# DLRM tower: a seventh table looked up by one-hot matmul, float32r two-part tables, a four-slot one-hot ring, regrouped gathers and a re-ordered pipeline

A Trainium2 kernel in raw Bass, reviewed for correctness before it was run.

## The reference

~~~python
import numpy as np
import jax
import jax.numpy as jnp
def _softmax(x, axis=-1):
    return jax.nn.softmax(x, axis=axis)
def _gelu(x):
    return jax.nn.gelu(x, approximate=True)
def _silu(x):
    return jax.nn.silu(x)
def _sigmoid(x):
    return jax.nn.sigmoid(x)
def _layernorm(x, axis=-1, eps=1e-05):
    m = jnp.mean(x, axis=axis, keepdims=True)
    v = jnp.var(x, axis=axis, keepdims=True)
    return (x - m) / jnp.sqrt(v + eps)
def _scatter_add(tgt, idx, src, axis=0):
    return tgt.at[idx].add(src)
def _segment_sum(src, seg, n):
    return jax.ops.segment_sum(src, seg, n)
kernel_name = 'mk_dlrm_tower_d1_rec_r8_ae0b7b'
def setup_inputs(seed: int=0):
    np.random.seed(seed)
    _w = jnp.asarray
    def _rec_inputs():
        import jax
        import jax.numpy as jnp
        _tk = jax.random.key(seed)
        dense_ctx = jax.random.normal(jax.random.fold_in(_tk, 190), (2048, 16), jnp.float32)
        ids = jnp.stack([jax.random.randint(jax.random.fold_in(_tk, 200 + f), (2048,), 0, v, jnp.int32) for f, v in enumerate([1250, 1000, 1250, 1250, 1000, 125000, 1000, 1250, 1000, 1250, 1250, 1250, 1000, 1250, 1250, 12500, 12500, 1000, 1250, 1250, 1250, 1250, 1250, 12500, 12500, 12500, 1250])], axis=1)
        tbl_0 = 0.05 * jax.random.normal(jax.random.fold_in(_tk, 500 + 0), (1250, 128), jnp.float32)
        tbl_1 = 0.05 * jax.random.normal(jax.random.fold_in(_tk, 500 + 1), (1000, 128), jnp.float32)
        tbl_2 = 0.05 * jax.random.normal(jax.random.fold_in(_tk, 500 + 2), (1250, 128), jnp.float32)
        tbl_3 = 0.05 * jax.random.normal(jax.random.fold_in(_tk, 500 + 3), (1250, 128), jnp.float32)
        tbl_4 = 0.05 * jax.random.normal(jax.random.fold_in(_tk, 500 + 4), (1000, 128), jnp.float32)
        tbl_5 = 0.05 * jax.random.normal(jax.random.fold_in(_tk, 500 + 5), (125000, 128), jnp.float32)
        tbl_6 = 0.05 * jax.random.normal(jax.random.fold_in(_tk, 500 + 6), (1000, 128), jnp.float32)
        tbl_7 = 0.05 * jax.random.normal(jax.random.fold_in(_tk, 500 + 7), (1250, 128), jnp.float32)
        tbl_8 = 0.05 * jax.random.normal(jax.random.fold_in(_tk, 500 + 8), (1000, 128), jnp.float32)
        tbl_9 = 0.05 * jax.random.normal(jax.random.fold_in(_tk, 500 + 9), (1250, 128), jnp.float32)
        tbl_10 = 0.05 * jax.random.normal(jax.random.fold_in(_tk, 500 + 10), (1250, 128), jnp.float32)
        tbl_11 = 0.05 * jax.random.normal(jax.random.fold_in(_tk, 500 + 11), (1250, 128), jnp.float32)
        tbl_12 = 0.05 * jax.random.normal(jax.random.fold_in(_tk, 500 + 12), (1000, 128), jnp.float32)
        tbl_13 = 0.05 * jax.random.normal(jax.random.fold_in(_tk, 500 + 13), (1250, 128), jnp.float32)
        tbl_14 = 0.05 * jax.random.normal(jax.random.fold_in(_tk, 500 + 14), (1250, 128), jnp.float32)
        tbl_15 = 0.05 * jax.random.normal(jax.random.fold_in(_tk, 500 + 15), (12500, 128), jnp.float32)
        tbl_16 = 0.05 * jax.random.normal(jax.random.fold_in(_tk, 500 + 16), (12500, 128), jnp.float32)
        tbl_17 = 0.05 * jax.random.normal(jax.random.fold_in(_tk, 500 + 17), (1000, 128), jnp.float32)
        tbl_18 = 0.05 * jax.random.normal(jax.random.fold_in(_tk, 500 + 18), (1250, 128), jnp.float32)
        tbl_19 = 0.05 * jax.random.normal(jax.random.fold_in(_tk, 500 + 19), (1250, 128), jnp.float32)
        tbl_20 = 0.05 * jax.random.normal(jax.random.fold_in(_tk, 500 + 20), (1250, 128), jnp.float32)
        tbl_21 = 0.05 * jax.random.normal(jax.random.fold_in(_tk, 500 + 21), (1250, 128), jnp.float32)
        tbl_22 = 0.05 * jax.random.normal(jax.random.fold_in(_tk, 500 + 22), (1250, 128), jnp.float32)
        tbl_23 = 0.05 * jax.random.normal(jax.random.fold_in(_tk, 500 + 23), (12500, 128), jnp.float32)
        tbl_24 = 0.05 * jax.random.normal(jax.random.fold_in(_tk, 500 + 24), (12500, 128), jnp.float32)
        tbl_25 = 0.05 * jax.random.normal(jax.random.fold_in(_tk, 500 + 25), (12500, 128), jnp.float32)
        tbl_26 = 0.05 * jax.random.normal(jax.random.fold_in(_tk, 500 + 26), (1250, 128), jnp.float32)
        _rk = jax.random.fold_in(_tk, 7)
        W_top1 = 0.0521996 * jax.random.normal(jax.random.fold_in(_tk, 801), (367, 512), jnp.float32)
        W_top2 = 0.0441942 * jax.random.normal(jax.random.fold_in(_tk, 802), (512, 256), jnp.float32)
        W_top3 = 0.0625 * jax.random.normal(jax.random.fold_in(_tk, 803), (256, 1), jnp.float32)
        b_top1 = jnp.zeros((512,), jnp.float32)
        b_top2 = jnp.zeros((256,), jnp.float32)
        return (dense_ctx, ids, tbl_0, tbl_1, tbl_2, tbl_3, tbl_4, tbl_5, tbl_6, tbl_7, tbl_8, tbl_9, tbl_10, tbl_11, tbl_12, tbl_13, tbl_14, tbl_15, tbl_16, tbl_17, tbl_18, tbl_19, tbl_20, tbl_21, tbl_22, tbl_23, tbl_24, tbl_25, tbl_26, W_top1, b_top1, W_top2, b_top2, W_top3)
    dense_ctx, ids, tbl_0, tbl_1, tbl_2, tbl_3, tbl_4, tbl_5, tbl_6, tbl_7, tbl_8, tbl_9, tbl_10, tbl_11, tbl_12, tbl_13, tbl_14, tbl_15, tbl_16, tbl_17, tbl_18, tbl_19, tbl_20, tbl_21, tbl_22, tbl_23, tbl_24, tbl_25, tbl_26, W_top1, b_top1, W_top2, b_top2, W_top3 = _rec_inputs()
    def _L0_rec_setup():
        import jax, jax.numpy as jnp
        import numpy as np
        NUM_FEATURES = 27
        EMBED_DIM = 128
        BATCH = 4096
        key = jax.random.key(seed)
        inputs = jax.random.normal(key, (BATCH, NUM_FEATURES, EMBED_DIM), dtype=jnp.float32)
        return {'inputs': inputs}
    _L0_rec_all = _L0_rec_setup()
    _L0_rec_in = {k: v for k, v in _L0_rec_all.items() if k in ()}
    del _L0_rec_all
    return {'dense_ctx': dense_ctx, 'ids': ids, 'tbl_0': tbl_0, 'tbl_1': tbl_1, 'tbl_2': tbl_2, 'tbl_3': tbl_3, 'tbl_4': tbl_4, 'tbl_5': tbl_5, 'tbl_6': tbl_6, 'tbl_7': tbl_7, 'tbl_8': tbl_8, 'tbl_9': tbl_9, 'tbl_10': tbl_10, 'tbl_11': tbl_11, 'tbl_12': tbl_12, 'tbl_13': tbl_13, 'tbl_14': tbl_14, 'tbl_15': tbl_15, 'tbl_16': tbl_16, 'tbl_17': tbl_17, 'tbl_18': tbl_18, 'tbl_19': tbl_19, 'tbl_20': tbl_20, 'tbl_21': tbl_21, 'tbl_22': tbl_22, 'tbl_23': tbl_23, 'tbl_24': tbl_24, 'tbl_25': tbl_25, 'tbl_26': tbl_26, 'W_top1': W_top1, 'b_top1': b_top1, 'W_top2': W_top2, 'b_top2': b_top2, 'W_top3': W_top3}
def reference(dense_ctx, ids, tbl_0, tbl_1, tbl_2, tbl_3, tbl_4, tbl_5, tbl_6, tbl_7, tbl_8, tbl_9, tbl_10, tbl_11, tbl_12, tbl_13, tbl_14, tbl_15, tbl_16, tbl_17, tbl_18, tbl_19, tbl_20, tbl_21, tbl_22, tbl_23, tbl_24, tbl_25, tbl_26, W_top1, b_top1, W_top2, b_top2, W_top3):
    import jax
    import jax.numpy as jnp
    def _L0_rec_ref(inputs):
        import jax, jax.numpy as jnp
        import numpy as np
        NUM_FEATURES = 27
        EMBED_DIM = 128
        BATCH = 4096
        interactions = jnp.einsum('bnd,bmd->bnm', inputs, inputs)
        n = inputs.shape[1]
        i, j = jnp.triu_indices(n, k=1)
        return interactions[:, i, j]
    e = jnp.stack([tbl_0[ids[:, 0]], tbl_1[ids[:, 1]], tbl_2[ids[:, 2]], tbl_3[ids[:, 3]], tbl_4[ids[:, 4]], tbl_5[ids[:, 5]], tbl_6[ids[:, 6]], tbl_7[ids[:, 7]], tbl_8[ids[:, 8]], tbl_9[ids[:, 9]], tbl_10[ids[:, 10]], tbl_11[ids[:, 11]], tbl_12[ids[:, 12]], tbl_13[ids[:, 13]], tbl_14[ids[:, 14]], tbl_15[ids[:, 15]], tbl_16[ids[:, 16]], tbl_17[ids[:, 17]], tbl_18[ids[:, 18]], tbl_19[ids[:, 19]], tbl_20[ids[:, 20]], tbl_21[ids[:, 21]], tbl_22[ids[:, 22]], tbl_23[ids[:, 23]], tbl_24[ids[:, 24]], tbl_25[ids[:, 25]], tbl_26[ids[:, 26]]], axis=1)
    z = _L0_rec_ref(e)
    z = z.reshape(z.shape[0], -1)
    h = jnp.concatenate([z, dense_ctx], axis=1)
    h = jnp.maximum(h @ W_top1 + b_top1, 0.0)
    h = jnp.maximum(h @ W_top2 + b_top2, 0.0)
    y = h @ W_top3
    return y
_drawn_inputs = setup_inputs
def setup_inputs(seed=0):
    import zlib
    import numpy as np
    out = dict(_drawn_inputs(seed))
    spreads = {'b_top1': (0.0, 0.1), 'b_top2': (0.0, 0.1)}
    factors = {}
    for name, (base, spread) in spreads.items():
        noise = np.random.default_rng([zlib.crc32(name.encode()), seed]).standard_normal(out[name].shape)
        drawn = base * np.exp(spread * noise) if base else spread * noise
        out[name] = jnp.asarray(drawn.astype(out[name].dtype))
    for name, factor in factors.items():
        out[name] = (out[name] * factor).astype(out[name].dtype)
    return out
~~~

## The kernel before

This version passed the check below.

~~~python
import numpy as np
import concourse.bass as bass
from concourse import mybir
from contextlib import ExitStack
P = 128
BATCH, NF, D, ND = 2048, 27, 128, 16
ROWS = [1250, 1000, 1250, 1250, 1000, 125000, 1000, 1250, 1000, 1250, 1250, 1250, 1000, 1250, 1250,
        12500, 12500, 1000, 1250, 1250, 1250, 1250, 1250, 12500, 12500, 12500, 1250]
H1, H2 = 512, 256
NOH = 6
ONEHOT = sorted(range(NF), key=lambda f: ROWS[f])[:NOH]
GATHER = [f for f in range(NF) if f not in ONEHOT]
ORDER = GATHER + ONEHOT
NG = len(GATHER)
KR = 125
KT = [ROWS[f] // KR for f in ONEHOT]
PARTS = 3
PAIR = 2 * P
NPAIR = BATCH // PAIR
FG = 3
TG = NG // FG
GATHERED = 16 * FG
FP = 32
GS = P // 4
GB = 4
NGB = GS // GB
HALF = (NF - 1) // 2
NZ = NF * HALF
ZROW = NF + HALF
NIN = NZ + ND
KC = -(-NIN // P)
LAST = NIN - (KC - 1) * P
def first_layer_rows():
    i, j = np.triu_indices(NF, k=1)
    number = {(int(a), int(b)): n for n, (a, b) in enumerate(zip(i, j))}
    rows = []
    for a in range(NF):
        for k in range(1, HALF + 1):
            x, y = ORDER[a], ORDER[(a + k) % NF]
            rows.append(number[min(x, y), max(x, y)])
    return rows + list(range(NZ, NIN))
def wait(eng, sem, value):
    if not isinstance(value, int) or value > 0:
        eng.wait_ge(sem, value)
def dlrm_tower(nc, ids, ids_t, dense, tables, w1, b1, w2, b2, w3, out):
    fp32, bf16, fp16, i32 = mybir.dt.float32, mybir.dt.bfloat16, mybir.dt.float16, mybir.dt.int32
    ALU, ACT = mybir.AluOpType, mybir.ActivationFunctionType
    ctx = ExitStack()
    with ctx:
        def sb(name, shape, dt):
            return ctx.enter_context(nc.sbuf_tensor(name, shape, dt))
        def sem(name):
            return ctx.enter_context(nc.semaphore(name))
        rows = [sb(f"rows{s}", [P, NG, D], fp32) for s in range(2)]
        emb = sb("emb", [P, 2 * P * FP], fp32)
        emb_g = emb[:, :].rearrange("p (s g q f) -> p s g q f", s=2, g=GS, q=4)
        emb_w = emb[:, :].rearrange("p (s g q f) -> p s f q g", s=2, g=GS, q=4)
        raw = [sb(f"raw{s}", [KR, max(KT), D], fp32) for s in range(2)]
        tab = [sb(f"tab{f}", [KR, PARTS, KT[f], D], bf16) for f in range(NOH)]
        onehot = [sb(f"onehot{f}", [KR, KT[f], PAIR], bf16) for f in range(NOH)]
        idx = [sb(f"idx{s}", [P, NF], i32) for s in range(2)]
        idb = sb("idb", [KR, NOH, PAIR], i32)
        idh = sb("idh", [KR, NOH, PAIR], fp16)
        rown_i = sb("rown_i", [KR, sum(sorted(set(KT)))], i32)
        rown = sb("rown", [KR, sum(sorted(set(KT)))], fp32)
        ident = sb("ident", [P, P], fp32)
        gram = [sb(f"gram{s}", [P, GS, NF], fp32) for s in range(2)]
        zrow = sb("zrow", [P, NF, ZROW], fp32)
        zin = [sb(f"zin{s}", [P, KC * P], fp32) for s in range(2)]
        h0 = sb("h0", [P, KC, PAIR], fp32)
        h1 = sb("h1", [P, H1 // P, PAIR], fp32)
        h2 = sb("h2", [P, H2 // P, PAIR], fp32)
        ysb = sb("ysb", [1, BATCH], fp32)
        w1s = sb("w1s", [P, KC, H1], fp32)
        w2s = sb("w2s", [P, H1 // P, H2], fp32)
        w3s = sb("w3s", [P, H2 // P], fp32)
        b1s = sb("b1s", [P, H1 // P], fp32)
        b2s = sb("b2s", [P, H2 // P], fp32)
        def bank(name):
            return ctx.enter_context(nc.psum_tensor(name, [P, 512], fp32))
        tb = [bank(f"tb{i}") for i in range(2)]
        gb = [bank(f"gb{i}") for i in range(2)]
        xb = [bank(f"xb{i}") for i in range(2)]
        mb = [bank(f"mb{i}") for i in range(2)]
        s_ident = sem("identity_built")
        s_rowi = sem("row_numbers_built")
        s_rown = sem("row_numbers_cast")
        s_zero = sem("pads_zeroed")
        s_idx = [sem(f"ids_loaded{s}") for s in range(2)]
        s_idb = sem("onehot_ids_loaded")
        s_idh = sem("onehot_ids_cast")
        s_free = sem("rows_free")
        s_oh = sem("onehot_made")
        s_raw = [sem(f"table_loaded{s}") for s in range(2)]
        s_hi = sem("table_high")
        s_rest = sem("table_rest")
        s_mid = sem("table_mid")
        s_tab = sem("table_split")
        s_wts = sem("weights_loaded")
        s_rows = [[sem(f"gathered{s}_{g}") for g in range(TG)] for s in range(2)]
        s_t, s_tf = sem("transposed"), sem("transposed_copied")
        s_g = sem("gram_done")
        s_gf = [sem(f"gram_copied{i}") for i in range(2)]
        s_x = [sem(f"x_done{i}") for i in range(2)]
        s_xf = [sem(f"x_copied{i}") for i in range(2)]
        s_m, s_mf = sem("layer_done"), sem("layer_copied")
        s_zt, s_zd, s_z = sem("products_turned"), sem("products_repeated"), sem("inputs_packed")
        s_dense = [sem(f"dense_loaded{s}") for s in range(2)]
        s_out = sem("out_stored")
        X = [0, 0, 1, 0, 1, 0]
        def x_onehot(p, f):
            return p * 4 + [1, 2, 1, 3, 2, 4][f]
        def x1_inputs(p, s):
            return p * 4 + 3 + s
        tcol = {t: sum(x for x in sorted(set(KT)) if x < t) for t in set(KT)}
        block = ctx.enter_context(nc.Block())
        @block.sync
        def _(sp):
            def load_ids(p, s):
                sp.dma_start(idx[s][:, :], ids[bass.ds((p * 2 + s) * P, P), :]).then_inc(s_idx[s], 16)
            def load_onehot_ids(p):
                src = ids_t[:, bass.ds(p * PAIR, PAIR)].rearrange("(o f) b -> o f b", o=1).to_broadcast([KR, NOH, PAIR])
                sp.dma_start(idb[:, :, :], src).then_inc(s_idb, 16)
            def load_dense(p, s):
                wait(sp, s_x[1], x1_inputs(p - 1, s))
                sp.dma_start(zin[s][:, NZ:NIN], dense[bass.ds((p * 2 + s) * P, P), :]).then_inc(s_dense[s], 16)
            def step(p, last):
                load_dense(p, 0)
                if not last:
                    sp.wait_ge(s_idh, p + 1)
                    load_onehot_ids(p + 1)
                    for g in range(TG):
                        sp.wait_ge(s_rows[0][g], (p + 1) * GATHERED)
                    load_ids(p + 1, 0)
                load_dense(p, 1)
                if not last:
                    for g in range(TG):
                        sp.wait_ge(s_rows[1][g], (p + 1) * GATHERED)
                    load_ids(p + 1, 1)
            load_ids(0, 0)
            load_ids(0, 1)
            load_onehot_ids(0)
            for f in range(NOH):
                if f >= 2:
                    sp.wait_ge(s_tab, f - 1)
                src = tables[ONEHOT[f]].rearrange("(p t) d -> p t d", t=KT[f])
                sp.dma_start(raw[f % 2][:, 0:KT[f], :], src).then_inc(s_raw[f % 2], 16)
            sp.dma_start(w1s[:, 0:KC - 1, :], w1[0:(KC - 1) * P, :].rearrange("(c p) n -> p c n", p=P)).then_inc(s_wts, 16)
            sp.dma_start(w1s[0:LAST, KC - 1, :], w1[(KC - 1) * P:NIN, :]).then_inc(s_wts, 16)
            sp.dma_start(w2s[:, :, :], w2.rearrange("(c p) n -> p c n", p=P)).then_inc(s_wts, 16)
            sp.dma_start(w3s[:, :], w3).then_inc(s_wts, 16)
            sp.dma_start(b1s[:, :], b1).then_inc(s_wts, 16)
            sp.dma_start(b2s[:, :], b2).then_inc(s_wts, 16)
            step(0, False)
            with sp.Fori(1, NPAIR - 1) as p:
                step(p, False)
            step(NPAIR - 1, True)
            sp.wait_ge(s_mf, 4 * NPAIR)
            sp.dma_start(out.rearrange("b o -> o b"), ysb[:, :]).then_inc(s_out, 16)
            sp.wait_ge(s_out, 16)
        @block.gpsimd
        def _(pool):
            def gather(p, s):
                pool.wait_ge(s_idx[s], p * 16 + 16)
                for g in range(TG):
                    wait(pool, s_t, (p - 1) * 2 * TG + s * TG + g + 1)
                    pool.sem_inc(s_free, 1)
                    for j in range(FG * g, FG * g + FG):
                        f = GATHER[j]
                        pool.indirect_dma_start(
                            out=rows[s][:, j, :], out_offset=None, in_=tables[f][:, :],
                            in_offset=bass.IndirectOffsetOnAxis(ap=idx[s][:, f:f + 1], axis=0),
                        ).then_inc(s_rows[s][g], 16)
            for t in sorted(set(KT)):
                pool.iota(rown_i[:, tcol[t]:tcol[t] + t], pattern=[[1, t]], base=0, channel_multiplier=t).then_inc(s_rowi, 1)
            pool.memset(ident[:, :], 0.0).then_inc(s_ident, 1)
            pool.wait_ge(s_ident, 1)
            pool.affine_select(out=ident[:, :], in_=ident[:, :], compare_op=ALU.not_equal, fill=1.0, base=0,
                               pattern=[[-1, P]], channel_multiplier=1).then_inc(s_ident, 1)
            for s in range(2):
                gather(0, s)
            with pool.Fori(1, NPAIR) as p:
                for s in range(2):
                    gather(p, s)
        @block.vector
        def _(dve):
            def make_onehot(p, f):
                if f == 0:
                    dve.wait_ge(s_idh, p + 1)
                wait(dve, s_x[X[f]], x_onehot(p - 1, f))
                for t in range(KT[f]):
                    ins = dve.tensor_scalar(onehot[f][:, t, :], idh[:, f, :],
                                            rown[:, tcol[KT[f]] + t:tcol[KT[f]] + t + 1], None, ALU.is_equal)
                ins.then_inc(s_oh, 1)
            def copy_gram(p, s, k):
                dve.wait_ge(s_g, p * 16 + s * NGB + k + 1)
                if k == 1:
                    wait(dve, s_zt, (p - 1) * 2 + s + 1)
                for q in range(4):
                    ins = dve.tensor_copy(
                        gram[s][32 * q:32 * q + 32, GB * k:GB * k + GB, :],
                        gb[1][32 * q:32 * q + 32, 0:GB * 4 * NF].rearrange("p (g c) -> p g c", g=GB)[:, :, NF * q:NF * q + NF])
                ins.then_inc(s_gf[1], 1)
            def pack_inputs(p, s):
                n = p * 2 + s
                dve.wait_ge(s_gf[0], p * 8 + 4 * s + 4)
                dve.wait_ge(s_gf[1], p * 8 + 4 * s + 4)
                wait(dve, s_z, n)
                dve.transpose(zrow[:, :, 0:FP], gram[s][:, :, :].rearrange("p g f -> p f g")).then_inc(s_zt, 1)
                dve.wait_ge(s_zt, n + 1)
                dve.tensor_copy(zrow[:, HALF + 1:NF, NF:ZROW], zrow[:, HALF + 1:NF, 0:HALF]).then_inc(s_zd, 1)
                dve.wait_ge(s_zd, n + 1)
                wait(dve, s_x[1], x1_inputs(p - 1, s))
                flat = zrow[:, :, :].rearrange("p a c -> p (a c)")
                diagonal = bass.AP(tensor=flat.tensor, offset=flat.offset + 1,
                                   ap=[list(flat.ap[0]), [ZROW + 1, NF], [1, HALF]])
                dve.tensor_copy(zin[s][:, 0:NZ].rearrange("p (a k) -> p a k", a=NF), diagonal).then_inc(s_z, 1)
            def step(p, last):
                if not last:
                    for f in range(NOH):
                        make_onehot(p + 1, f)
                for s in range(2):
                    for k in range(1, NGB, 2):
                        copy_gram(p, s, k)
                    pack_inputs(p, s)
            for s in range(2):
                dve.memset(zin[s][:, NIN:KC * P], 0.0)
            dve.memset(emb[:, :].rearrange("p (b f) -> p b f", f=FP)[:, :, NF:FP], 0.0).then_inc(s_zero, 1)
            dve.wait_ge(s_rowi, len(set(KT)))
            dve.tensor_copy(rown[:, :], rown_i[:, :]).then_inc(s_rown, 1)
            dve.wait_ge(s_rown, 1)
            for f in range(NOH):
                make_onehot(0, f)
                w = raw[f % 2][:, 0:KT[f], :]
                dve.wait_ge(s_hi, f + 1)
                dve.tensor_tensor(w, w, tab[f][:, 0, :, :], ALU.subtract).then_inc(s_rest, 1)
                dve.wait_ge(s_mid, f + 1)
                dve.tensor_tensor(tab[f][:, 2, :, :], w, tab[f][:, 1, :, :], ALU.subtract).then_inc(s_tab, 1)
            step(0, False)
            with dve.Fori(1, NPAIR - 1) as p:
                step(p, False)
            step(NPAIR - 1, True)
        @block.scalar
        def _(act):
            def cast_ids(p):
                act.wait_ge(s_idb, p * 16 + 16)
                wait(act, s_oh, p * NOH)
                act.activation(idh[:, :, :], idb[:, :, :], ACT.Copy).then_inc(s_idh, 1)
            def copy_onehot(p, f):
                act.wait_ge(s_x[X[f]], x_onehot(p, f))
                if f == 0:
                    wait(act, s_g, p * 16)
                act.activation(emb_w[:, :, NG + f, :, :], xb[X[f]][:, 0:PAIR].rearrange("p (s q g) -> p s q g", s=2, q=4),
                               ACT.Copy).then_inc(s_xf[X[f]], 1)
            def copy_transposed(p, s, g):
                act.wait_ge(s_t, p * 2 * TG + s * TG + g + 1)
                act.activation(emb_w[:, s, FG * g:FG * g + FG, :, :],
                               tb[(s * TG + g) % 2][:, 0:FG * P].rearrange("p (f q b) -> p f q b", f=FG, q=4), ACT.Copy).then_inc(s_tf, 1)
            def copy_gram(p, s, k):
                act.wait_ge(s_g, p * 16 + s * NGB + k + 1)
                if k == 0:
                    wait(act, s_zt, (p - 1) * 2 + s + 1)
                for q in range(4):
                    ins = act.activation(
                        gram[s][32 * q:32 * q + 32, GB * k:GB * k + GB, :],
                        gb[0][32 * q:32 * q + 32, 0:GB * 4 * NF].rearrange("p (g c) -> p g c", g=GB)[:, :, NF * q:NF * q + NF],
                        ACT.Copy)
                ins.then_inc(s_gf[0], 1)
            def copy_inputs(p, s):
                act.wait_ge(s_x[1], x1_inputs(p, s))
                if s == 0:
                    wait(act, s_m, p * 4 - 2)
                act.activation(h0[:, :, s * P:s * P + P], xb[1][:, 0:KC * P].rearrange("p (c b) -> p c b", c=KC),
                               ACT.Copy).then_inc(s_xf[1], 1)
            def copy_layer(p, u):
                act.wait_ge(s_m, p * 4 + u + 1)
                if u < 2:
                    for c in range(2):
                        ins = act.activation(h1[:, 2 * u + c, :], mb[u][:, c * PAIR:c * PAIR + PAIR], ACT.Relu,
                                             bias=b1s[:, 2 * u + c:2 * u + c + 1])
                elif u == 2:
                    for c in range(2):
                        ins = act.activation(h2[:, c, :], mb[0][:, c * PAIR:c * PAIR + PAIR], ACT.Relu, bias=b2s[:, c:c + 1])
                else:
                    ins = act.activation(ysb[:, bass.ds(p * PAIR, PAIR)], mb[1][0:1, 0:PAIR], ACT.Copy)
                ins.then_inc(s_mf, 1)
            def step(p, first, last):
                copy_onehot(p, 0)
                if not last:
                    cast_ids(p + 1)
                copy_transposed(p, 0, 0)
                copy_transposed(p, 0, 1)
                copy_onehot(p, 1)
                if not first:
                    copy_inputs(p - 1, 1)
                copy_transposed(p, 0, 2)
                copy_transposed(p, 0, 3)
                copy_onehot(p, 2)
                if not first:
                    copy_layer(p - 1, 0)
                    copy_layer(p - 1, 1)
                copy_onehot(p, 3)
                if not first:
                    copy_layer(p - 1, 2)
                copy_transposed(p, 0, 4)
                copy_onehot(p, 4)
                if not first:
                    copy_layer(p - 1, 3)
                copy_transposed(p, 0, 5)
                copy_transposed(p, 0, 6)
                copy_onehot(p, 5)
                copy_transposed(p, 1, 0)
                copy_transposed(p, 1, 1)
                for k in range(0, NGB - 2, 2):
                    copy_gram(p, 0, k)
                    copy_transposed(p, 1, 2 + k // 2)
                copy_gram(p, 0, NGB - 2)
                copy_transposed(p, 1, 5)
                copy_transposed(p, 1, 6)
                for k in range(0, NGB, 2):
                    copy_gram(p, 1, k)
                    if k == NGB // 2:
                        copy_inputs(p, 0)
            cast_ids(0)
            for f in range(NOH):
                w = raw[f % 2][:, 0:KT[f], :]
                act.wait_ge(s_raw[f % 2], 16 * (f // 2 + 1))
                act.activation(tab[f][:, 0, :, :], w, ACT.Copy).then_inc(s_hi, 1)
                act.wait_ge(s_rest, f + 1)
                act.activation(tab[f][:, 1, :, :], w, ACT.Copy).then_inc(s_mid, 1)
            act.wait_ge(s_zero, 1)
            step(0, True, False)
            with act.Fori(1, NPAIR - 1) as p:
                step(p, False, False)
            step(NPAIR - 1, False, True)
            copy_inputs(NPAIR - 1, 1)
            for u in range(4):
                copy_layer(NPAIR - 1, u)
        @block.tensor
        def _(pe):
            def lookup(p, f, first=False):
                pe.wait_ge(s_oh, p * NOH + f + 1)
                if first:
                    pe.wait_ge(s_tab, f + 1)
                wait(pe, s_xf[X[f]], x_onehot(p, f) - 1)
                n = KT[f] * PARTS
                for i in range(n):
                    t, part = divmod(i, PARTS)
                    ins = pe.matmul(xb[X[f]][:, 0:PAIR], tab[f][:, part, t, :], onehot[f][:, t, :],
                                    start=(i == 0), stop=(i == n - 1))
                ins.then_inc(s_x[X[f]], 1)
            def transpose_rows(p, s, g):
                pe.wait_ge(s_rows[s][g], (p + 1) * GATHERED)
                wait(pe, s_tf, p * 2 * TG + s * TG + g - 1)
                for j in range(FG):
                    ins = pe.transpose(tb[(s * TG + g) % 2][:, j * P:j * P + P], rows[s][:, FG * g + j, :], ident[:, :])
                ins.then_inc(s_t, 1)
            def gram_products(p, s, k):
                if k == 0:
                    pe.wait_ge(s_tf, p * 2 * TG + s * TG + TG)
                    pe.wait_ge(s_xf[0], x_onehot(p, NOH - 1))
                    pe.wait_ge(s_xf[1], x_onehot(p, NOH - 2))
                wait(pe, s_gf[k % 2], p * 8 + 4 * s + k // 2)
                for j in range(GB):
                    x = emb_g[:, s, GB * k + j, :, :]
                    ins = pe.matmul(gb[k % 2][:, j * 4 * NF:(j + 1) * 4 * NF], x.rearrange("p q f -> p (q f)"), x[:, :, 0:NF],
                                    start=True, stop=True)
                ins.then_inc(s_g, 1)
            def transpose_inputs(p, s):
                pe.wait_ge(s_z, p * 2 + s + 1)
                pe.wait_ge(s_dense[s], p * 16 + 16)
                wait(pe, s_xf[1], x1_inputs(p, s) - 1)
                for c in range(KC):
                    ins = pe.transpose(xb[1][:, c * P:c * P + P], zin[s][:, c * P:c * P + P], ident[:, :])
                ins.then_inc(s_x[1], 1)
            def layer1(p, u):
                pe.wait_ge(s_xf[1], x1_inputs(p, 1))
                for c in (2 * u, 2 * u + 1):
                    for k in range(KC):
                        n = P if k < KC - 1 else LAST
                        ins = pe.matmul(mb[u][:, (c % 2) * PAIR:(c % 2 + 1) * PAIR], w1s[0:n, k, c * P:c * P + P],
                                        h0[0:n, k, :], start=(k == 0), stop=(k == KC - 1))
                ins.then_inc(s_m, 1)
            def layer2(p):
                pe.wait_ge(s_mf, p * 4 + 2)
                for c in range(H2 // P):
                    for k in range(H1 // P):
                        ins = pe.matmul(mb[0][:, c * PAIR:(c + 1) * PAIR], w2s[:, k, c * P:c * P + P], h1[:, k, :],
                                        start=(k == 0), stop=(k == H1 // P - 1))
                ins.then_inc(s_m, 1)
            def layer3(p):
                pe.wait_ge(s_mf, p * 4 + 3)
                for k in range(H2 // P):
                    ins = pe.matmul(mb[1][0:1, 0:PAIR], w3s[:, k:k + 1], h2[:, k, :], start=(k == 0), stop=(k == H2 // P - 1))
                ins.then_inc(s_m, 1)
            def step(p, first):
                lookup(p, 0, first)
                transpose_rows(p, 0, 0)
                transpose_rows(p, 0, 1)
                lookup(p, 1, first)
                if not first:
                    transpose_inputs(p - 1, 1)
                transpose_rows(p, 0, 2)
                transpose_rows(p, 0, 3)
                lookup(p, 2, first)
                if not first:
                    layer1(p - 1, 0)
                    layer1(p - 1, 1)
                lookup(p, 3, first)
                if not first:
                    layer2(p - 1)
                transpose_rows(p, 0, 4)
                lookup(p, 4, first)
                if not first:
                    layer3(p - 1)
                transpose_rows(p, 0, 5)
                transpose_rows(p, 0, 6)
                lookup(p, 5, first)
                transpose_rows(p, 1, 0)
                transpose_rows(p, 1, 1)
                for k in range(NGB):
                    gram_products(p, 0, k)
                    if k in (1, 3, 5):
                        transpose_rows(p, 1, 2 + k // 2)
                    if k == NGB - 2:
                        transpose_rows(p, 1, 5)
                        transpose_rows(p, 1, 6)
                for k in range(NGB):
                    gram_products(p, 1, k)
                    if k == NGB // 2:
                        transpose_inputs(p, 0)
            pe.wait_ge(s_ident, 2)
            pe.wait_ge(s_zero, 1)
            step(0, True)
            pe.wait_ge(s_wts, 16 * 6)
            with pe.Fori(1, NPAIR) as p:
                step(p, False)
            q = NPAIR - 1
            transpose_inputs(q, 1)
            layer1(q, 0)
            layer1(q, 1)
            layer2(q)
            layer3(q)
def kernel(**inputs):
    from concourse import bacc
    from concourse.bass_utils import run_bass_kernel_spmd
    ids = np.asarray(inputs["ids"])
    arrays = {"ids": ids, "ids_t": ids[:, ONEHOT].T, "dense": inputs["dense_ctx"],
              "w1": np.asarray(inputs["W_top1"])[first_layer_rows()], "b1": np.asarray(inputs["b_top1"]).reshape(-1, P).T,
              "w2": inputs["W_top2"], "b2": np.asarray(inputs["b_top2"]).reshape(-1, P).T,
              "w3": np.asarray(inputs["W_top3"]).reshape(-1, P).T}
    arrays.update({f"tbl_{f}": inputs[f"tbl_{f}"] for f in range(NF)})
    arrays = {k: np.ascontiguousarray(v) for k, v in arrays.items()}
    nc = bacc.Bacc("TRN2", target_bir_lowering=False, num_devices=1)
    ap = {k: nc.dram_tensor(k, v.shape, mybir.dt.from_np(v.dtype), kind="ExternalInput").ap() for k, v in arrays.items()}
    out = nc.dram_tensor("out", (BATCH, 1), mybir.dt.float32, kind="ExternalOutput").ap()
    dlrm_tower(nc, ap["ids"], ap["ids_t"], ap["dense"], [ap[f"tbl_{f}"] for f in range(NF)],
               ap["w1"], ap["b1"], ap["w2"], ap["b2"], ap["w3"], out)
    result = run_bass_kernel_spmd(nc, [arrays], core_ids=[0])
    return result.results[0]["out"]
~~~

## The change

The change moves one 1250-row table from indirect gathers to the one-hot matmul path, leaving 20 gathered features in five groups of four. Each one-hot table is now split into two float32r parts instead of three bf16 parts: a masked upper part and the exact remainder, both made on the vector engine. To fit in SBUF, the one-hot matrices share a ring of four buffers and the output row reuses the table staging buffer. The step order on the vector, scalar and tensor engines is rearranged to suit the ring and the shorter transpose sequence.

~~~diff
--- before.py
+++ after.py
@@ -6,19 +6,21 @@
 BATCH, NF, D, ND = 2048, 27, 128, 16
 ROWS = [1250, 1000, 1250, 1250, 1000, 125000, 1000, 1250, 1000, 1250, 1250, 1250, 1000, 1250, 1250,
         12500, 12500, 1000, 1250, 1250, 1250, 1250, 1250, 12500, 12500, 12500, 1250]
 H1, H2 = 512, 256
-NOH = 6
+NOH = 7
 ONEHOT = sorted(range(NF), key=lambda f: ROWS[f])[:NOH]
 GATHER = [f for f in range(NF) if f not in ONEHOT]
 ORDER = GATHER + ONEHOT
 NG = len(GATHER)
 KR = 125
 KT = [ROWS[f] // KR for f in ONEHOT]
-PARTS = 3
+PARTS = 2
+UPPER = -1 << 12
+RING = 4
 PAIR = 2 * P
 NPAIR = BATCH // PAIR
-FG = 3
+FG = 4
 TG = NG // FG
 GATHERED = 16 * FG
 FP = 32
 GS = P // 4
@@ -42,9 +44,9 @@
 def wait(eng, sem, value):
     if not isinstance(value, int) or value > 0:
         eng.wait_ge(sem, value)
 def dlrm_tower(nc, ids, ids_t, dense, tables, w1, b1, w2, b2, w3, out):
-    fp32, bf16, fp16, i32 = mybir.dt.float32, mybir.dt.bfloat16, mybir.dt.float16, mybir.dt.int32
+    fp32, fp32r, fp16, i32 = mybir.dt.float32, mybir.dt.float32r, mybir.dt.float16, mybir.dt.int32
     ALU, ACT = mybir.AluOpType, mybir.ActivationFunctionType
     ctx = ExitStack()
     with ctx:
         def sb(name, shape, dt):
@@ -54,11 +56,12 @@
         rows = [sb(f"rows{s}", [P, NG, D], fp32) for s in range(2)]
         emb = sb("emb", [P, 2 * P * FP], fp32)
         emb_g = emb[:, :].rearrange("p (s g q f) -> p s g q f", s=2, g=GS, q=4)
         emb_w = emb[:, :].rearrange("p (s g q f) -> p s f q g", s=2, g=GS, q=4)
-        raw = [sb(f"raw{s}", [KR, max(KT), D], fp32) for s in range(2)]
-        tab = [sb(f"tab{f}", [KR, PARTS, KT[f], D], bf16) for f in range(NOH)]
-        onehot = [sb(f"onehot{f}", [KR, KT[f], PAIR], bf16) for f in range(NOH)]
+        raw = sb("raw", [KR, 2, max(KT), D], fp32)
+        upper = sb("upper", [KR, max(KT), D], fp32)
+        tab = [sb(f"tab{f}", [KR, PARTS, KT[f], D], fp32r) for f in range(NOH)]
+        onehot = [sb(f"onehot{b}", [KR, max(KT[b::RING]), PAIR], fp32r) for b in range(RING)]
         idx = [sb(f"idx{s}", [P, NF], i32) for s in range(2)]
         idb = sb("idb", [KR, NOH, PAIR], i32)
         idh = sb("idh", [KR, NOH, PAIR], fp16)
         rown_i = sb("rown_i", [KR, sum(sorted(set(KT)))], i32)
@@ -69,9 +72,9 @@
         zin = [sb(f"zin{s}", [P, KC * P], fp32) for s in range(2)]
         h0 = sb("h0", [P, KC, PAIR], fp32)
         h1 = sb("h1", [P, H1 // P, PAIR], fp32)
         h2 = sb("h2", [P, H2 // P, PAIR], fp32)
-        ysb = sb("ysb", [1, BATCH], fp32)
+        ysb = raw[0:1, :, :, :].rearrange("p s t d -> p (s t d)")[:, 0:BATCH]
         w1s = sb("w1s", [P, KC, H1], fp32)
         w2s = sb("w2s", [P, H1 // P, H2], fp32)
         w3s = sb("w3s", [P, H2 // P], fp32)
         b1s = sb("b1s", [P, H1 // P], fp32)
@@ -91,11 +94,9 @@
         s_idh = sem("onehot_ids_cast")
         s_free = sem("rows_free")
         s_oh = sem("onehot_made")
         s_raw = [sem(f"table_loaded{s}") for s in range(2)]
-        s_hi = sem("table_high")
-        s_rest = sem("table_rest")
-        s_mid = sem("table_mid")
+        s_up = sem("table_masked")
         s_tab = sem("table_split")
         s_wts = sem("weights_loaded")
         s_rows = [[sem(f"gathered{s}_{g}") for g in range(TG)] for s in range(2)]
         s_t, s_tf = sem("transposed"), sem("transposed_copied")
@@ -106,13 +107,13 @@
         s_m, s_mf = sem("layer_done"), sem("layer_copied")
         s_zt, s_zd, s_z = sem("products_turned"), sem("products_repeated"), sem("inputs_packed")
         s_dense = [sem(f"dense_loaded{s}") for s in range(2)]
         s_out = sem("out_stored")
-        X = [0, 0, 1, 0, 1, 0]
+        X = [0, 0, 1, 0, 1, 0, 1]
         def x_onehot(p, f):
-            return p * 4 + [1, 2, 1, 3, 2, 4][f]
+            return p * (5 if X[f] else 4) + [1, 2, 1, 3, 2, 4, 3][f]
         def x1_inputs(p, s):
-            return p * 4 + 3 + s
+            return p * 5 + 4 + s
         tcol = {t: sum(x for x in sorted(set(KT)) if x < t) for t in set(KT)}
         block = ctx.enter_context(nc.Block())
         @block.sync
         def _(sp):
@@ -141,11 +142,11 @@
             load_ids(0, 1)
             load_onehot_ids(0)
             for f in range(NOH):
                 if f >= 2:
-                    sp.wait_ge(s_tab, f - 1)
+                    sp.wait_ge(s_tab, 2 * f - 2)
                 src = tables[ONEHOT[f]].rearrange("(p t) d -> p t d", t=KT[f])
-                sp.dma_start(raw[f % 2][:, 0:KT[f], :], src).then_inc(s_raw[f % 2], 16)
+                sp.dma_start(raw[:, f % 2, 0:KT[f], :], src).then_inc(s_raw[f % 2], 16)
             sp.dma_start(w1s[:, 0:KC - 1, :], w1[0:(KC - 1) * P, :].rearrange("(c p) n -> p c n", p=P)).then_inc(s_wts, 16)
             sp.dma_start(w1s[0:LAST, KC - 1, :], w1[(KC - 1) * P:NIN, :]).then_inc(s_wts, 16)
             sp.dma_start(w2s[:, :, :], w2.rearrange("(c p) n -> p c n", p=P)).then_inc(s_wts, 16)
             sp.dma_start(w3s[:, :], w3).then_inc(s_wts, 16)
@@ -183,14 +184,26 @@
                 for s in range(2):
                     gather(p, s)
         @block.vector
         def _(dve):
+            def split_table(f):
+                w, u = raw[:, f % 2, 0:KT[f], :], upper[:, 0:KT[f], :]
+                dve.wait_ge(s_raw[f % 2], 16 * (f // 2 + 1))
+                wait(dve, s_tab, 2 * f)
+                dve.tensor_scalar(u.bitcast(i32), w.bitcast(i32), UPPER, None, ALU.bitwise_and).then_inc(s_up, 1)
+                dve.wait_ge(s_up, f + 1)
+                dve.tensor_tensor(tab[f][:, 1, :, :], w, u, ALU.subtract).then_inc(s_tab, 1)
+                dve.tensor_copy(tab[f][:, 0, :, :], u).then_inc(s_tab, 1)
             def make_onehot(p, f):
                 if f == 0:
                     dve.wait_ge(s_idh, p + 1)
-                wait(dve, s_x[X[f]], x_onehot(p - 1, f))
+                if f >= RING:
+                    dve.wait_ge(s_x[X[f - RING]], x_onehot(p, f - RING))
+                else:
+                    before = f + RING if f + RING < NOH else f
+                    wait(dve, s_x[X[before]], x_onehot(p - 1, before))
                 for t in range(KT[f]):
-                    ins = dve.tensor_scalar(onehot[f][:, t, :], idh[:, f, :],
+                    ins = dve.tensor_scalar(onehot[f % RING][:, t, :], idh[:, f, :],
                                             rown[:, tcol[KT[f]] + t:tcol[KT[f]] + t + 1], None, ALU.is_equal)
                 ins.then_inc(s_oh, 1)
             def copy_gram(p, s, k):
                 dve.wait_ge(s_g, p * 16 + s * NGB + k + 1)
@@ -214,33 +227,38 @@
                 flat = zrow[:, :, :].rearrange("p a c -> p (a c)")
                 diagonal = bass.AP(tensor=flat.tensor, offset=flat.offset + 1,
                                    ap=[list(flat.ap[0]), [ZROW + 1, NF], [1, HALF]])
                 dve.tensor_copy(zin[s][:, 0:NZ].rearrange("p (a k) -> p a k", a=NF), diagonal).then_inc(s_z, 1)
-            def step(p, last):
+            def step(p, first, last):
+                if not first:
+                    for f in range(RING, NOH):
+                        make_onehot(p, f)
                 if not last:
-                    for f in range(NOH):
-                        make_onehot(p + 1, f)
+                    make_onehot(p + 1, 0)
+                    make_onehot(p + 1, 1)
                 for s in range(2):
                     for k in range(1, NGB, 2):
                         copy_gram(p, s, k)
                     pack_inputs(p, s)
+                if not last:
+                    make_onehot(p + 1, 2)
+                    make_onehot(p + 1, 3)
             for s in range(2):
                 dve.memset(zin[s][:, NIN:KC * P], 0.0)
             dve.memset(emb[:, :].rearrange("p (b f) -> p b f", f=FP)[:, :, NF:FP], 0.0).then_inc(s_zero, 1)
             dve.wait_ge(s_rowi, len(set(KT)))
             dve.tensor_copy(rown[:, :], rown_i[:, :]).then_inc(s_rown, 1)
             dve.wait_ge(s_rown, 1)
             for f in range(NOH):
-                make_onehot(0, f)
-                w = raw[f % 2][:, 0:KT[f], :]
-                dve.wait_ge(s_hi, f + 1)
-                dve.tensor_tensor(w, w, tab[f][:, 0, :, :], ALU.subtract).then_inc(s_rest, 1)
-                dve.wait_ge(s_mid, f + 1)
-                dve.tensor_tensor(tab[f][:, 2, :, :], w, tab[f][:, 1, :, :], ALU.subtract).then_inc(s_tab, 1)
-            step(0, False)
+                if f < RING:
+                    make_onehot(0, f)
+                split_table(f)
+                if f >= RING:
+                    make_onehot(0, f)
+            step(0, True, False)
             with dve.Fori(1, NPAIR - 1) as p:
-                step(p, False)
-            step(NPAIR - 1, True)
+                step(p, False, False)
+            step(NPAIR - 1, False, True)
         @block.scalar
         def _(act):
             def cast_ids(p):
                 act.wait_ge(s_idb, p * 16 + 16)
@@ -285,50 +303,43 @@
                     ins = act.activation(ysb[:, bass.ds(p * PAIR, PAIR)], mb[1][0:1, 0:PAIR], ACT.Copy)
                 ins.then_inc(s_mf, 1)
             def step(p, first, last):
                 copy_onehot(p, 0)
-                if not last:
-                    cast_ids(p + 1)
                 copy_transposed(p, 0, 0)
                 copy_transposed(p, 0, 1)
                 copy_onehot(p, 1)
                 if not first:
                     copy_inputs(p - 1, 1)
                 copy_transposed(p, 0, 2)
-                copy_transposed(p, 0, 3)
                 copy_onehot(p, 2)
                 if not first:
                     copy_layer(p - 1, 0)
                     copy_layer(p - 1, 1)
                 copy_onehot(p, 3)
                 if not first:
                     copy_layer(p - 1, 2)
+                copy_transposed(p, 0, 3)
+                if not last and not first:
+                    cast_ids(p + 1)
+                copy_onehot(p, 4)
+                if not first:
+                    copy_layer(p - 1, 3)
                 copy_transposed(p, 0, 4)
-                copy_onehot(p, 4)
-                if not first:
-                    copy_layer(p - 1, 3)
-                copy_transposed(p, 0, 5)
-                copy_transposed(p, 0, 6)
                 copy_onehot(p, 5)
+                if first:
+                    cast_ids(p + 1)
+                copy_onehot(p, 6)
                 copy_transposed(p, 1, 0)
                 copy_transposed(p, 1, 1)
-                for k in range(0, NGB - 2, 2):
+                for k in range(0, NGB, 2):
                     copy_gram(p, 0, k)
-                    copy_transposed(p, 1, 2 + k // 2)
-                copy_gram(p, 0, NGB - 2)
-                copy_transposed(p, 1, 5)
-                copy_transposed(p, 1, 6)
+                    if k < NGB - 2:
+                        copy_transposed(p, 1, 2 + k // 2)
                 for k in range(0, NGB, 2):
                     copy_gram(p, 1, k)
                     if k == NGB // 2:
                         copy_inputs(p, 0)
             cast_ids(0)
-            for f in range(NOH):
-                w = raw[f % 2][:, 0:KT[f], :]
-                act.wait_ge(s_raw[f % 2], 16 * (f // 2 + 1))
-                act.activation(tab[f][:, 0, :, :], w, ACT.Copy).then_inc(s_hi, 1)
-                act.wait_ge(s_rest, f + 1)
-                act.activation(tab[f][:, 1, :, :], w, ACT.Copy).then_inc(s_mid, 1)
             act.wait_ge(s_zero, 1)
             step(0, True, False)
             with act.Fori(1, NPAIR - 1) as p:
                 step(p, False, False)
@@ -340,14 +351,14 @@
         def _(pe):
             def lookup(p, f, first=False):
                 pe.wait_ge(s_oh, p * NOH + f + 1)
                 if first:
-                    pe.wait_ge(s_tab, f + 1)
+                    pe.wait_ge(s_tab, 2 * f + 2)
                 wait(pe, s_xf[X[f]], x_onehot(p, f) - 1)
                 n = KT[f] * PARTS
                 for i in range(n):
                     t, part = divmod(i, PARTS)
-                    ins = pe.matmul(xb[X[f]][:, 0:PAIR], tab[f][:, part, t, :], onehot[f][:, t, :],
+                    ins = pe.matmul(xb[X[f]][:, 0:PAIR], tab[f][:, part, t, :], onehot[f % RING][:, t, :],
                                     start=(i == 0), stop=(i == n - 1))
                 ins.then_inc(s_x[X[f]], 1)
             def transpose_rows(p, s, g):
                 pe.wait_ge(s_rows[s][g], (p + 1) * GATHERED)
@@ -357,10 +368,10 @@
                 ins.then_inc(s_t, 1)
             def gram_products(p, s, k):
                 if k == 0:
                     pe.wait_ge(s_tf, p * 2 * TG + s * TG + TG)
-                    pe.wait_ge(s_xf[0], x_onehot(p, NOH - 1))
-                    pe.wait_ge(s_xf[1], x_onehot(p, NOH - 2))
+                    pe.wait_ge(s_xf[X[NOH - 2]], x_onehot(p, NOH - 2))
+                    pe.wait_ge(s_xf[X[NOH - 1]], x_onehot(p, NOH - 1))
                 wait(pe, s_gf[k % 2], p * 8 + 4 * s + k // 2)
                 for j in range(GB):
                     x = emb_g[:, s, GB * k + j, :, :]
                     ins = pe.matmul(gb[k % 2][:, j * 4 * NF:(j + 1) * 4 * NF], x.rearrange("p q f -> p (q f)"), x[:, :, 0:NF],
@@ -400,32 +411,28 @@
                 lookup(p, 1, first)
                 if not first:
                     transpose_inputs(p - 1, 1)
                 transpose_rows(p, 0, 2)
-                transpose_rows(p, 0, 3)
                 lookup(p, 2, first)
                 if not first:
                     layer1(p - 1, 0)
                     layer1(p - 1, 1)
                 lookup(p, 3, first)
                 if not first:
                     layer2(p - 1)
+                transpose_rows(p, 0, 3)
+                lookup(p, 4, first)
+                if not first:
+                    layer3(p - 1)
                 transpose_rows(p, 0, 4)
-                lookup(p, 4, first)
-                if not first:
-                    layer3(p - 1)
-                transpose_rows(p, 0, 5)
-                transpose_rows(p, 0, 6)
                 lookup(p, 5, first)
+                lookup(p, 6, first)
                 transpose_rows(p, 1, 0)
                 transpose_rows(p, 1, 1)
                 for k in range(NGB):
                     gram_products(p, 0, k)
                     if k in (1, 3, 5):
                         transpose_rows(p, 1, 2 + k // 2)
-                    if k == NGB - 2:
-                        transpose_rows(p, 1, 5)
-                        transpose_rows(p, 1, 6)
                 for k in range(NGB):
                     gram_products(p, 1, k)
                     if k == NGB // 2:
                         transpose_inputs(p, 0)
~~~

## The check

The check is the build for the chip, then a run in the instruction-level simulator with its race detector on. The run must end, and the outputs must be finite and agree with the reference within bounds. The ways it can end:

A. it passes
B. a data race: two accesses to the same memory (SBUF, PSUM or DRAM) that nothing orders, a PSUM bank conflict among them
C. a semaphore race: a wait that different increments can meet, or an increment or clear that is not ordered with a wait and can change what the wait sees
D. deadlock or hang: instructions wait on each other for ever, whether the build finds the cycle, the simulator stops, or the run times out
E. NaN or inf turns up in an output or on the way
F. wrong values: finite, but they differ from the reference by more than the check allows
G. a read of memory that was never written or still holds another tile's data, or an access out of bounds
H. the build refuses the kernel: no space, an operand or instruction that the hardware rules do not allow, or a check of the builder such as low-precision accumulation
I. the chip stops the program with an error

## The review, before the run

**Derived constants.** `ONEHOT` is the six 1000-row tables plus table 0, so `KT` is six 8s and a 10. `NG` = 20, `TG` = 5, `GATHERED` = 64. The 1250 ids are below 2048, so `idh` in fp16 is exact. `tcol` is {8: 0, 10: 8}, and two iotas meet `len(set(KT))`.

**One-hot ring.** Buffers 0, 1 and 2 hold f = 0/4, 1/5 and 2/6; buffer 3 holds f = 3.
- For f ≥ 4, `dve.wait_ge(s_x[X[f - RING]], x_onehot(p, f - RING))` waits for the lookup that read the buffer in this trip.
- For f < 4, `before` is 4, 5, 6, 3, the last reader in trip p-1.
- The DVE order is (p,0), (p,1), (p,2), (p,3), then (p,4..6) at the next step. This matches `pe.wait_ge(s_oh, p * NOH + f + 1)`.

**xb counters.**
- On PE, `s_x[1]` per trip is lookup 2 → 5p+1, 4 → 5p+2, 6 → 5p+3, `transpose_inputs(p,0)` → 5p+4, and `transpose_inputs(p,1)` in the next step → 5p+5.
- `s_x[0]` runs 4p+1..4p+4 for f = 0, 1, 3, 5.
- ACT copies in the same order, so `x_onehot(p, f) - 1` guards each bank. The gram waits resolve to 4p+4 and 5p+3.

**idh reuse.** `cast_ids(p+1)` waits for `s_oh` ≥ 7(p+1), so `make_onehot(p,6)` has finished reading.

**Deadlock.**
- In steady state ACT's cast sits before `copy_onehot(p,4)`. It needs `make_onehot(p,6)`, which needs only lookup(p,2), already behind it on PE.
- DVE then needs lookups (p,4) and (p,5), neither of which needs later DVE work.
- In the prologue, `make_onehot(0,4..6)` needs lookups 0..2, whose tables were split earlier.
- The load of f = 6 waits for `s_tab` ≥ 10, which is split 4, and that precedes any blocked DVE wait on it.
- In the first step the cast follows `copy_onehot(0,5)`, and DVE has made all seven matrices by then.

**Table split.**
- `raw` slot reuse: `2 * f - 2` is both increments of split f-2.
- `upper` is protected by `wait(dve, s_tab, 2 * f)`, and its read by `s_up`.
- `s_raw[0]` reaches 64 over f = 0, 2, 4, 6, and each load follows the previous wait through `s_tab`.

**ysb over raw.** 2·10·128 = 2560 elements hold 2048. The first write is `copy_layer(0,3)`. It follows `s_m`, hence PE's lookup(0,6), hence `s_tab` ≥ 14, hence every read of `raw`. The final store waits for `s_mf` = 32.

**Transposes.** Ten per pair alternate `tb` correctly, since s = 1 starts on bank 1 and ten is even. `FG * P` = 512 fp32 fills exactly one bank. PE and ACT list groups in the same order, and k = 1, 3, 5 gives groups 2, 3, 4. `s_tf` ≥ n-1 guards reuse, and `copy_onehot(p,0)` still waits for all of the last trip's grams before `emb` is rewritten.

**Gathers.** Four DMAs of 16 give 64 per group. `rows` reuse waits on `s_t`, and `idx` reuse on every group.

**Space.** The tensors total about 208,232 bytes per partition. The Trainium skill's "SBUF — State Buffer" page gives about 208 KiB usable, 212,992 bytes. It fits with under 5 KiB left, and would not without the `ysb` alias.

**Numerics.** `-1 << 12` is -4096, or 0xFFFFF000, leaving 11 explicit mantissa bits. The remainder has at most 12 significant bits, so each part is short and the subtraction is exact. The Trainium skill's "DVE: scalar operands, raw-bit mode, write accounting and state across instructions" says a bitwise immediate is a raw pattern, so the integer and the `i32` bitcasts suit it. Both matmul operands are float32r, written as float32r by DVE, with 256 columns into one fp32 bank. One-hot values 0 and 1 are exact.

**Least trusted place.** The float32r path together with `bitwise_and` on bitcast views: an operand rule of the builder, or a wrongly encoded negative immediate, would show there. Nothing in the code points to either, and the ordering closes everywhere.

A 81%, B 4%, C 2%, D 3%, E 1%, F 3%, G 1%, H 5%, I 0%.

Forecast: A

## The result

The version passed the check.

## An earlier try

An earlier version of this change deadlocked:

~~~text
DeadlockException: Deadlock detected!
simulate(): machine quiescent with 61 timeline(s) still parked — deadlock:
  core 0 I-1015: parked on SemWait { wait: SyncWait { sync_type: semaphore, id: 127, ant_name: Some("gram_done"), wait_mode: sem_ge_imm, wait_value: Some(1), wait_reg: None }, receive_overhead_ns: 8 }
  core 0 I-1016: parked on DeviceAcquire { device: Engine { engine: Activation, component: WAIT_STAGE }, role: OTHER, parts: DeviceParts { mask: 65535, mode: 0 } }
  core 0 I-1017: parked on DeviceAcquire { device: Engine { engine: Activation, component: WAIT_STAGE }, role: OTHER, parts: DeviceParts { mask: 65535, mode: 0 } }
  core 0 I-1018: parked on DeviceAcquire { device: Engine { engine: Activation, component: WAIT_STAGE }, role: OTHER, parts: DeviceParts { mask: 65535, mode: 0 } }
  core 0 I-1020: parked on DeviceAcquire { device: Engine { engine: Activation, component: WAIT_STAGE }, role: OTHER, parts: DeviceParts { mask: 65535, mode: 0 } }
  core 0 I-1022: parked on DeviceAcquire { device: Engine { engine: Activation, component: WAIT_STAGE }, role: OTHER, parts: DeviceParts { mask: 65535, mode: 0 } }
[cut]
~~~

From that version to this one:

~~~diff
--- before.py
+++ after.py
@@ -369,8 +369,8 @@
             def gram_products(p, s, k):
                 if k == 0:
                     pe.wait_ge(s_tf, p * 2 * TG + s * TG + TG)
-                    pe.wait_ge(s_xf[0], x_onehot(p, NOH - 1))
-                    pe.wait_ge(s_xf[1], x_onehot(p, NOH - 2))
+                    pe.wait_ge(s_xf[X[NOH - 2]], x_onehot(p, NOH - 2))
+                    pe.wait_ge(s_xf[X[NOH - 1]], x_onehot(p, NOH - 1))
                 wait(pe, s_gf[k % 2], p * 8 + 4 * s + k // 2)
                 for j in range(GB):
                     x = emb_g[:, s, GB * k + j, :, :]
~~~

## Why

**The gram waits.** The earlier try decides this place, because it differs from this version only in the two `s_xf` lines of `gram_products`.

In the kernel before, feature `NOH - 1` = 5 used bank 0 and feature `NOH - 2` = 4 used bank 1, so fixed indices 0 and 1 were right. With `X = [0, 0, 1, 0, 1, 0, 1]`, feature 6 uses bank 1 and feature 5 uses bank 0. The earlier lines therefore checked each target against the other bank's counter.

At p = 0, `s_xf[1], x_onehot(p, NOH - 2)` asked for 4. On ACT, features 2, 4 and 6 raise `s_xf[1]` to 3 before any gram copy. The fourth increment is `copy_inputs(0, 0)`, which waits for `transpose_inputs(0, 0)`.

- On PE the waiter is `gram_products(0, 0, 0)`. `transpose_inputs(p, 0)` comes after it, in the s = 1 gram loop.
- On ACT, `copy_gram(0, 0, 0)` comes before `copy_inputs(0, 0)` and waits for the first gram.

So PE waits for an ACT increment that itself needs later PE work, while ACT is stopped at the gram copy. The log shows that end: `"gram_done"` with `wait_value: Some(1)`, and later instructions held in the Activation wait stage. Only ACT's copy for p, s, k = 0 asks for 1; DVE's first asks for 2.

The new lines take the index from `X`. The targets become 4p + 4 on `s_xf[0]` and 5p + 3 on `s_xf[1]`, and both are reached before the grams.

**The one-hot ring.** Buffers 0, 1 and 2 serve two features each. The next trip's matrix for f < 3 waits through `before = f + RING if f + RING < NOH else f`, the buffer's last reader. Waiting on f itself would let DVE overwrite buffer 0 while `lookup(p, 4)` reads it (not run).

**The id cast.** `wait(act, s_oh, p * NOH)` needs all seven matrices of the trip, and the seventh waits for `lookup(p, 2)` to free its buffer. The cast now stands after `copy_onehot(p, 2)` on ACT.

In its old place, straight after `copy_onehot(p, 0)`, it would have stopped trip 0. `lookup(0, 2)` follows `transpose_rows(p, 0, 2)` on PE, which waits for `copy_transposed(0, 0, 0)`, and that would come after the cast on ACT (not run).

**Table staging.** Each split now raises `s_tab` twice, and `sp.wait_ge(s_tab, 2 * f - 2)` follows. The old target `f - 1` would have let the load of f = 3 overwrite slot 1 at a count of 2, before table 1 was split (not run).

**The output row over `raw`.** The first write is `copy_layer(0, 3)`. It needs `layer3(0)`, which PE issues after `lookup(0, 6)` waited for `s_tab` to reach 14. All splits are done by then, so no staging read remains.

**Numbers.** The mask keeps 11 stored fraction bits, and the remainder is an exact difference. The passing run shows the result is within bounds. It does not show how many bits a float32r matmul keeps, how much margin is left, or whether two parts are needed.

## On a chip

The float32r lookups rest on a precision that nothing shown states for the chip, so the simulator's agreement does not settle the values there. The semaphore order is in the code itself, but no chip run is shown.

## The review in hindsight

The forecast was right. The step that decided it was "The gram waits resolve to 4p+4 and 5p+3", set against per-bank counts derived from the PE and ACT order. The earlier try failed on just that pairing, so the line with most at stake was checked with numbers, though in one short sentence.

One statement is looser than the code. The review says of the first step that "DVE has made all seven matrices by then", when the cast follows `copy_onehot(0, 5)`. `lookup(0, 5)` needs only the sixth matrix. DVE still has `split_table(6)` and `make_onehot(0, 6)` after that, so the seventh may be unfinished. The conclusion holds for another reason: those two need the table load and `lookup(0, 2)`, and no ACT work that comes after the cast.

The least trust went to the float32r operands and the mask, which built and ran.

## What to carry to other kernels

When work alternates between counters through a table such as `X`, adding one item can change which counter the last items use. Take both the counter and its target from the same item, and recheck every wait that names a counter by a fixed number. For each target, count the increments that the producing engine can reach without work behind the waiter; if one still missing depends on work behind the waiter, the kernel hangs. When buffers become a shared ring, check also that each wait for "all made" stands after the work on its own engine that the freeing of the last buffer needs.
